# A change to a kernel

A Trainium2 kernel in raw Bass. Each change is traced through the code before it is run; then its result is given, and at the end why.

## The inputs

From the reference program:

~~~python
kernel_name = 'mk_seq_preln_d1_jaxref_r4_d73c2d'
_drawn_inputs = setup_inputs
def setup_inputs(seed: int=0):
    np.random.seed(seed)
    _w = jnp.asarray
    def _L0_attn_setup():
        import jax, jax.numpy as jnp
        import numpy as np
        D_MODEL = 256
        NUM_HEADS = 16
        B, S = (1, 1024)
        key = jax.random.key(seed)
        kx, kq, kk, kv, ko = jax.random.split(key, 5)
        std = (1.0 / D_MODEL) ** 0.5
        def trunc(k):
            return std * jax.random.truncated_normal(k, -3.0, 3.0, (D_MODEL, D_MODEL), dtype=jnp.float32)
        return {'x': jax.random.normal(kx, (B, S, D_MODEL), dtype=jnp.float32), 'W_Q': trunc(kq), 'W_K': trunc(kk), 'W_V': trunc(kv), 'W_O': trunc(ko)}
    _L0_attn_in = _L0_attn_setup()
    def _L0_ffn_setup():
        import jax, jax.numpy as jnp
        import numpy as np
        HIDDEN = 256
        MOE_FF = 128
        SHARED_FF = 704
        NUM_EXPERTS = 16
        TOP_K = 2
        NORM_TOPK = True
        key = jax.random.key(seed)
        ks = jax.random.split(key, 8)
        s = 0.02
        return {'layer_input': jax.random.normal(ks[0], (1, 512, HIDDEN), dtype=jnp.float32), 'gate_w': jax.random.normal(ks[1], (NUM_EXPERTS, HIDDEN), dtype=jnp.float32) * s, 'w_gate_up': jax.random.normal(ks[2], (NUM_EXPERTS, HIDDEN, 2 * MOE_FF), dtype=jnp.float32) * s, 'w_down': jax.random.normal(ks[3], (NUM_EXPERTS, MOE_FF, HIDDEN), dtype=jnp.float32) * s, 'shared_w_gate': jax.random.normal(ks[4], (SHARED_FF, HIDDEN), dtype=jnp.float32) * s, 'shared_w_up': jax.random.normal(ks[5], (SHARED_FF, HIDDEN), dtype=jnp.float32) * s, 'shared_w_down': jax.random.normal(ks[6], (HIDDEN, SHARED_FF), dtype=jnp.float32) * s, 'shared_gate_w': jax.random.normal(ks[7], (1, HIDDEN), dtype=jnp.float32) * s}
    _L0_ffn_in = _L0_ffn_setup()
    _d = {'L0_attn_x': _L0_attn_in['x'], 'L0_attn_W_Q': _L0_attn_in['W_Q'], 'L0_attn_W_K': _L0_attn_in['W_K'], 'L0_attn_W_V': _L0_attn_in['W_V'], 'L0_attn_W_O': _L0_attn_in['W_O'], 'L0_ffn_gate_w': _L0_ffn_in['gate_w'], 'L0_ffn_w_gate_up': _L0_ffn_in['w_gate_up'], 'L0_ffn_w_down': _L0_ffn_in['w_down'], 'L0_ffn_shared_w_gate': _L0_ffn_in['shared_w_gate'], 'L0_ffn_shared_w_up': _L0_ffn_in['shared_w_up'], 'L0_ffn_shared_w_down': _L0_ffn_in['shared_w_down'], 'L0_ffn_shared_gate_w': _L0_ffn_in['shared_gate_w']}
    _x0 = _d['L0_attn_x']
    _d['L0_attn_x'] = jax.random.normal(jax.random.fold_in(jax.random.key(seed), 1), (8, 512, 256), dtype=_x0.dtype)
    del _x0
    return _d
def setup_inputs(seed=0):
    import zlib
    import numpy as np
    out = dict(_drawn_inputs(seed))
    spreads = {}
    factors = {'L0_ffn_gate_w': 7.261,
     'L0_ffn_w_gate_up': 6.734,
     'L0_ffn_w_down': 6.73,
     'L0_ffn_shared_w_gate': 4.117,
     'L0_ffn_shared_w_up': 4.06,
     'L0_ffn_shared_w_down': 4.078,
     'L0_ffn_shared_gate_w': 8.0}
    for name, (base, spread) in spreads.items():
        noise = np.random.default_rng([zlib.crc32(name.encode()), seed]).standard_normal(out[name].shape)
        drawn = base * np.exp(spread * noise) if base else spread * noise
        out[name] = jnp.asarray(drawn.astype(out[name].dtype))
    for name, factor in factors.items():
        out[name] = (out[name] * factor).astype(out[name].dtype)
    return out
~~~

## The kernel

This version passes the check below. Parts that the changes do not touch are left out, as marked.

~~~python
import concourse.bass as bass
from concourse import mybir
from contextlib import ExitStack
P = 128
B, S, D = 8, 512, 256
H, DH = 16, 16
DK = D // P
TB = S // P
NT = B * TB
HU = 8
GH = 4
UNITS = H // HU
GROUPS = HU // GH
STRIP = P // GH
# ... lines 15 to 18 left out
SCALE = float(DH) ** -0.5
HALVES = 2
SLOTS_U = HU // HALVES
PARTS = 4
ROWS = P // HALVES
# ... lines 24 to 54 left out
def steps_of_batch(it):
    before, this, after = it >= 1, it < B, it + 1 < B
# ... lines 57 to 60 left out
    steps += phase_steps(it, 0, this, before, {(0, 1): only(before, ("oT", (old, 1))),
                                               (0, 3): only(after, ("xT", (new, 0)), ("xT", (new, 1))),
                                               (1, 0): only(after, ("Q", (new, 0))),
                                               (1, 1): only(after, ("K", (new, 0))),
                                               (1, 3): only(before, ("PV", (old, 2)))})
    steps += only(before, ("PV", (old, 3))) + only(this, ("mT", (it, 0)))
    steps += only(after, ("Q", (new, 1))) + only(before, ("oT", (old, 2)), ("oT", (old, 3))) + only(after, ("K", (new, 1)))
    steps += phase_steps(it, 1, this, this, {(0, 1): only(before, ("oTT", (old, 0)), ("oTT", (old, 1))),
                                             (0, 3): only(before, ("O", (old, 0)), ("O", (old, 1)), ("moments_x1", old)),
                                             (1, 0): only(after, ("V", (new, 0))) + only(it == B - 1, ("W", 0)),
                                             (1, 1): only(after, ("V", (new, 1))),
                                             (1, 2): only(it + 2 < B, ("moments_x", it + 2)) + only(it == B - 1, ("W", 1)),
                                             (1, 3): only(this, ("PV", (it, 0)))})
    steps += only(it == B - 1, ("W", 2), ("W", 3)) + only(it >= 2, ("R", old - 1))
    steps += only(before, ("x2T", (old, 0)), ("x2T", (old, 1))) + only(this, ("oT", (it, 0)), ("mT", (it, 1)))
    steps += only(before, ("L", (old, 0)), ("L", (old, 1)))
    steps += only(it == B, ("W", 4), ("W", 5), ("R", old))
    return steps
START_STEPS = [("moments_x", 0)] + [(kind, (0, k)) for kind, k in
                                    (("xT", 0), ("xT", 1), ("Q", 0), ("K", 0), ("Q", 1), ("K", 1), ("V", 0), ("V", 1))] + [("moments_x", 1)]
EMPTIED_BY = {"xT": "dve", "Q": "dve", "K": "dve", "max": "dve", "mT": "act", "V": "act", "oT": "dve", "oTT": "dve",
              "O": "dve", "x2T": "act", "L": "dve"}
BANKS_OF = {"S": HALVES, "PV": 1}
SPLIT_STEPS = ("xT", "Q", "K", "oTT")
class Schedule:
    def __init__(self):
        self.batches = [START_STEPS] + [steps_of_batch(it) for it in range(B + 1)]
        self.steps = [step for part in self.batches for step in part]
        self.place = {step: n for n, step in enumerate(self.steps)}
        assert len(self.place) == len(self.steps)
        self.banked = [(*step, n) for step in self.steps for n in range(BANKS_OF.get(step[0], step[0] in EMPTIED_BY))]
        self.banked_place = {step: n for n, step in enumerate(self.banked)}
# ... lines 93 to 104 left out
    def bank(self, kind, which, n=0):
        return self.banked_place[kind, which, n] % BANKS
    def freed(self, kind, which, n=0):
        if kind == "S":
            b, u, g, p = which
            return "exp", HALVES * (PAIRS * (GROUPS * (UNITS * b + u) + g) + p) + n + 1
        if kind == "PV":
            return "copy", UNITS * GROUPS * which[0] + which[1] + 1
        return EMPTIED_BY[kind], self.upto(EMPTIED_BY[kind], kind, which)
    def bank_before(self, kind, which, n=0):
        place = self.banked_place[kind, which, n] - BANKS
        return self.freed(*self.banked[place]) if place >= 0 else None
def is_number(value, *which):
    return isinstance(value, int) and value in which
class Chain:
    def __init__(self, engine, sem):
        self.engine, self.sem, self.n = engine, sem, 0
    def step(self, instruction):
        instruction.then_inc(self.sem, 1)
        self.n += 1
    def wait(self):
        self.engine.wait_ge(self.sem, self.n)
class Ticks(Chain):
# ... lines 128 to 130 left out
    def tick(self):
        if self.n:
            self.wait()
        self.step(self.tiny())
# ... lines 135 to 139 left out
def build_attention(nc, ctx, ident, stacks, projected, w_lo, x, wq, wk, wv, wo, gates, shared_up, shared_down, logits_all, top, index,
                    qk_dram, x1_dram, xn2_dram, xg_dram):
# ... lines 142 to 147 left out
    def sem(name):
        return ctx.enter_context(nc.semaphore(name))
# ... lines 150 to 159 left out
    even = stacks[:, :].rearrange("p (n s t) -> p n s t", n=2 * UNITS, s=SLOTS_U)
    qk = projected[:, :].rearrange("p (u op part t) -> p u op part t", u=UNITS, op=2, part=2)
    qk_sb = [qk[:, u] for u in range(UNITS)]
    q_st = [[even[:, 2 * u], sb(f"q_st{u}", [P, SLOTS_U, S], f32r)] for u in range(UNITS)]
    k_st = [[even[:, 2 * u + 1], sb(f"k_st{u}", [P, SLOTS_U, S], f32r)] for u in range(UNITS)]
    up_parts, down_parts, stage, xn_f, _ = ffn_views(stacks, projected, w_lo)
    chunks = []
    for src, (hi, lo) in ((shared_up, up_parts), (shared_down, down_parts)):
        width = FF if src is shared_up else EW
        for first in range(0, src.shape[1], width):
            cols = slice(first, first + width)
            chunks.append((src[:, cols], hi[:, cols], lo[:, cols]))
    assert len(chunks) == 6
    v_aug = [sb(f"v_aug{n}", [P, TB, H, STRIP], f32) for n in range(2)]
    probs = sb("probs", [P, GROUPS, PAIRS * PAIR], f32)
    wstage = probs[:, 0, 0:4 * DK * D].rearrange("p (n k d) -> p n k d", n=4, k=DK)
    const_rows = probs[0:P // PARTS, 1, 0:2 * SLOTS_U * S].rearrange("p (op n) -> p op n", op=2)
    neg_max = [sb(f"neg_max{u}", [P, TB, HU], f32) for u in range(UNITS)]
    max_row = [sb(f"max_row{u}", [HU, S], f32r) for u in range(UNITS)]
    o_raw = sb("o_raw", [P, 2, S], f32)
    inverse = sb("inverse", [P, TB, GH], f32)
    o_tok = sb("o_tok", [P, TB, D], f32)
    oT_hi, oT_lo = sb("oT_hi", [P, DK, S], f32r), sb("oT_lo", [P, DK, S], f32r)
    x1 = sb("x1", [P, TB, D], f32)
    xn2 = sb("xn2", [P, TB, D], f32)
    x2T = sb("x2T", [P, DK, S], f32)
    stats = [sb(f"stats{n}", [P, TB, 6], f32) for n in range(2)]
    mean_var = [sb(f"mean_var{n}", [P, TB, 2], f32) for n in range(2)]
    rstd = [sb(f"rstd{n}", [P, TB], f32) for n in range(2)]
    pool_scratch, dve_scratch = sb("pool_scratch", [1, 1], f32), sb("dve_scratch", [1, 1], f32)
# ... lines 190 to 195 stand in the diff
    moments_done = [sem(f"moments_done{n}") for n in range(2)]
    rstd_done, xn_done, xn2_done = sem("rstd_done"), sem("xn_done"), sem("xn2_done")
# ... lines 198 to 205 stand in the diff
    emptied = {**freed, "exp": exp_done, "copy": o_copied}
    x1_out, xn2_out = sem("x1_out"), sem("xn2_out")
    shared_in, shared_hi, shared_lo = [sem("shared_in0"), sem("shared_in1")], sem("shared_hi"), sem("shared_lo")
    first_in = sem("first_in")
    dve_chain, pool_chain, dve_ticks, pool_ticks = (sem(n) for n in ("dve_chain", "pool_chain", "dve_ticks", "pool_ticks"))
    x_v = x.rearrange("b (t p) d -> b p t d", p=P)
    x1_v = x1_dram.rearrange("(b t p) d -> b p t d", b=B, p=P)
    xn2_v = xn2_dram.rearrange("(b t p) d -> b p t d", b=B, p=P)
    plan = Schedule()
    Q_PARTS, K_PARTS = (0, 0, 1), (0, 1, 0)
    WRITES_U, READS_U = 6, 2
# ... lines 217 to 223 stand in the diff
        cols = tile[:, u * P:(u + 1) * P]
        return cols.rearrange("p (h d s) -> p h d s", h=HALVES, d=DH) if n < 2 else cols
    def weight_source(n, k, u):
        cols = wstage[:, n, k, u * P:(u + 1) * P]
        return cols.rearrange("p (s h d) -> p h d s", h=HALVES, d=DH) if n < 2 else cols
# ... lines 229 to 244 stand in the diff
                sp.wait_ge(scores_ready, GROUPS * PAIRS * (UNITS * (b - 2) + u + 1))
            for op, dst in enumerate((q_st[u][b % 2], k_st[u][b % 2])):
                sp.dma_start(dst[:, :, :].bitcast(f32), qk_dram[u, op]).then_inc(stack_in[u], 16)
        def max_rows(b, u):
            sp.wait_ge(freed["act"], plan.freed("mT", (b, u))[1])
            for half in range(HALVES):
                row = half * ROWS + PART_M
                sp.dma_start(q_st[u][b % 2][row:row + 1].bitcast(f32).rearrange("o s t -> o (s t)"),
                             max_row[u][half * SLOTS_U:(half + 1) * SLOTS_U, :].bitcast(f32)).then_inc(max_row_in[u], 16)
        def zero_rows(n):
            if n == 0:
                sp.wait_ge(zeros_made, 1)
            sp.dma_start(xg_dram[n * 4:(n + 1) * 4].rearrange("t p d -> p t d"), zeros[:, :].unsqueeze(1).to_broadcast([P, 4, D])).then_inc(zero_rows_out, 16)
        def shared_weights(n):
# ... lines 259 to 265 stand in the diff
        def body(it):
            before, this, after = it >= 1, it < B, it + 1 < B
            if it + 2 < B:
                sp.wait_ge(xn_done, it + 2)
                sp.dma_start(xb[:, :, :], x_v[it + 2]).then_inc(x_in, 16)
            if before:
                if it >= 2:
                    sp.wait_ge(x1_out, 16 * (it - 1))
                    sp.wait_ge(xn2_done, it - 1)
                sp.dma_start(x1[:, :, :], x_v[it - 1]).then_inc(xres_in, 16)
            if after:
                stack_out_of_sbuf(it + 1, 0)
            if this:
                max_rows(it, 0)
            if it == B - 1:
                shared_weights(0)
                shared_weights(1)
                sp.wait_ge(xn2_out, 16)
                sp.dma_start(xn_f, xn2_v[0]).then_inc(first_in, 16)
            if after:
                stack_back(it + 1, 0)
                stack_out_of_sbuf(it + 1, 1)
                stack_back(it + 1, 1)
            if before:
                sp.wait_ge(freed["dve"], plan.freed("O", (it - 1, 1))[1])
                sp.dma_start(x1_v[it - 1], x1[:, :, :]).then_inc(x1_out, 16)
            for n in range(it * 3, min(it * 3 + 3, ZERO_DMAS)):
                zero_rows(n)
            if it == B - 1:
                shared_weights(2)
                shared_weights(3)
            if this:
                max_rows(it, 1)
            if it == B:
                shared_weights(4)
                shared_weights(5)
            if before:
                sp.wait_ge(xn2_done, it)
                sp.dma_start(xn2_v[it - 1], xn2[:, :, :]).then_inc(xn2_out, 16)
        sp.dma_start(xb[:, :, :], x_v[0]).then_inc(x_in, 16)
        for n, w in enumerate((wq, wk, wv, wo)):
            sp.dma_start(wstage[:, n], w).then_inc(weights_in[n], 16)
        sp.dma_start(gates_sb[:, :, :], gates).then_inc(gates_in, 16)
        sp.wait_ge(rows_made, 2)
        for u in range(UNITS):
            for op in range(2):
                sp.dma_start(qk_dram[u, op].rearrange("(hd n) s t -> n hd (s t)", n=PARTS)[PART_M], const_rows[:, op]).then_inc(const_rows_out, 16)
# ... lines 313 to 320 stand in the diff
        sp.wait_ge(xn2_out, 16 * B)
        sp.wait_ge(zero_rows_out, 16 * ZERO_DMAS)
        sp.wait_ge(first_in, 16)
    @block.gpsimd
    def _(pool):
        chain = Chain(pool, pool_chain)
        ticks = Ticks(pool, pool_ticks, lambda: pool.tensor_tensor(out=pool_scratch[:, 0:1], in0=minus_half[0:1, 0:1],
                                                                   in1=minus_half[0:1, 0:1], op=ALU.add))
        def layer_norm(n, source, target, apply=True):
            mv = mean_var[n]
            chain.step(pool.tensor_scalar(out=rstd[n][:, :], in0=mv[:, :, 1], scalar1=EPS, scalar2=None, op0=ALU.add))
            chain.wait()
            power = pool.tensor_tensor(out=rstd[n][:, :], in0=rstd[n][:, :], in1=minus_half[:, :], op=ALU.pow)
            if not apply:
                power.then_inc(rstd_done, 1)
                return
            chain.step(power)
            chain.wait()
            ticks.tick()
            for t in range(TB):
                out = pool.tensor_scalar(out=target[:, t, :], in0=source[:, t, :], scalar1=mv[:, t, 0:1],
                                         scalar2=rstd[n][:, t:t + 1], op0=ALU.subtract, op1=ALU.mult)
            return out
        def masks(b, group):
            G, g = b * UNITS * GROUPS + group, group % GROUPS
            for p in range(PAIRS):
# ... lines 347 to 349 left out
                for first_col, step, number in [[(0, BANK, 2)], [(0, BANK, 2), (3 * P, BANK, 2)], [(0, 2 * P, 4)]][(p >= 2) + (p >= 4)]:
                    diagonal = v.rearrange("p (k n) -> p k n", n=step)[:, :, first_col:first_col + P]
# ... lines 352 to 354 left out
        def norm_x(b):
            pool.wait_ge(moments_done[0], b + 1)
            ticks.tick()
            pool.wait_ge(work_ready, plan.upto("ready", "xT", (b - 1, 1)))
            layer_norm(0, xb, xn).then_inc(xn_done, 1)
        def norm_x1(b):
            pool.wait_ge(moments_done[1], b + 1)
            if b:
                pool.wait_ge(xn2_out, 16 * b)
                pool.wait_ge(work_ready, plan.upto("ready", "x2T", (b - 1, 1)))
            ticks.tick()
            if b < B - 1:
                layer_norm(1, x1, xn2).then_inc(xn2_done, 1)
            else:
                layer_norm(1, x1, xn2, apply=False)
        chain.step(pool.memset(minus_half[:, :], -0.5))
        chain.step(pool.memset(ident[:, :], 0.0))
        chain.step(pool.memset(ident16[:, :], 0.0))
        chain.step(pool.memset(mask16[:, :], 0.0))
        chain.wait()
        for m in (ident, ident16):
            chain.step(pool.affine_select(out=m[:, :], in_=m[:, :], compare_op=ALU.not_equal, fill=1.0, base=0,
                                          pattern=[[-1, P]], channel_multiplier=1))
        chain.step(pool.affine_select(out=mask16[:, :], in_=mask16[:, :], compare_op=ALU.is_ge, fill=NEG, base=0,
                                      pattern=[[-1, P]], channel_multiplier=1))
# ... lines 380 to 389 stand in the diff
            pool.wait_ge(shared_hi, n + 1)
            pool.tensor_tensor(out=lo, in0=stage[:, n % 2, 0:hi.shape[1]], in1=hi.bitcast(f32), op=ALU.subtract).then_inc(shared_lo, 1)
        for it in range(B + 1):
            if it + 1 < B:
                norm_x(it + 1)
            if it >= 1:
                masks(it - 1, 2)
                masks(it - 1, 3)
            if it < B:
                masks(it, 0)
            if it >= 1:
                norm_x1(it - 1)
            if it == B - 1:
                shared_lower(0)
                shared_lower(1)
            if it < B:
                masks(it, 1)
            if it == B - 1:
                shared_lower(2)
                shared_lower(3)
        shared_lower(4)
        shared_lower(5)
    @block.scalar
    def _(act):
        def split_weights(n):
            act.wait_ge(weights_in[n], 16)
            for k in range(DK):
                for u in range(UNITS):
                    act.activation(weight_view(w_hi[:, n, k], n, u), weight_source(n, k, u), ACT.Copy).then_inc(w_hi_made, 1)
        def step(kind, which):
            if kind in EMPTIED_BY and kind not in ("max", "oT", "O", "L"):
                act.wait_ge(work_ready, plan.upto("ready", kind, which))
                bank = ps_w[:, plan.bank(kind, which), :]
            if kind == "xT":
# ... lines 424 to 433 stand in the diff
                b, u = which
                if b:
                    act.wait_ge(max_row_in[u], rows_ready(b - 1))
                act.activation(max_row[u][:, :], bank[0:HU, :], ACT.Copy).then_inc(freed["act"], 1)
            elif kind == "V":
                b, n = which
                act.activation(v_aug[b % 2][:, 2 * n:2 * n + 2, :, 0:DH], bank.rearrange("p (t h d) -> p t h d", t=2, h=H), ACT.Copy)\
                   .then_inc(freed["act"], 1)
            elif kind == "x2T":
                act.activation(x2T[:, which[1], :], bank, ACT.Copy).then_inc(freed["act"], 1)
            elif kind == "S":
                b, u, g, p = which
                G = GROUPS * (UNITS * b + u) + g
                if p == 0 and G >= GROUPS:
                    act.wait_ge(pv_done, G - GROUPS + 1)
                act.wait_ge(scores_ready, PAIRS * G + p + 1)
                for half in range(HALVES):
                    act.activation(probs[:, g, p * PAIR + half * BANK:p * PAIR + (half + 1) * BANK],
                                   ps_w[:, plan.bank(kind, which, half), :], ACT.Exp).then_inc(exp_done, 1)
            elif kind == "PV":
                b, group = which
                G = UNITS * GROUPS * b + group
                act.wait_ge(pv_done, G + 1)
                if G >= 2:
                    act.wait_ge(work_ready, plan.upto("ready", "oT", ((G - 2) // (UNITS * GROUPS), (G - 2) % (UNITS * GROUPS))))
                act.activation(o_raw[:, G % 2, :], ps_w[:, plan.bank(kind, which), :], ACT.Copy).then_inc(o_copied, 1)
            elif kind == "W":
                hi = chunks[which][1]
                act.wait_ge(shared_in[which % 2], 16 * (which // 2 + 1))
                act.activation(hi, stage[:, which % 2, 0:hi.shape[1]], ACT.Copy).then_inc(shared_hi, 1)
        for n in range(4):
            split_weights(n)
        for part in plan.batches:
            for kind, which in part:
                step(kind, which)
    @block.vector
    def _(dve):
        ticks = Ticks(dve, dve_ticks, lambda: dve.memset(dve_scratch[:, :], 0.0))
        chain = Chain(dve, dve_chain)
# ... lines 473 to 477 left out
        def moments(n, source):
            for t in range(TB):
                chain.step(dve.bn_stats(out=stats[n][:, t, :], in_=source[:, t, :]))
            chain.wait()
# ... lines 482 to 485 left out
        def lower(kind, which, hi_part, lo_part, scale=1.0):
            dve.wait_ge(hi_done, plan.upto("hi", kind, which))
            dve.scalar_tensor_tensor(out=lo_part, in0=ps_w[:, plan.bank(kind, which), :], scalar=scale,
                                     in1=hi_part.bitcast(f32), op0=ALU.mult, op1=ALU.subtract).then_inc(freed["dve"], 1)
        def step(kind, which):
            if kind in ("max", "oT", "O", "L"):
                dve.wait_ge(work_ready, plan.upto("ready", kind, which))
                bank = ps_w[:, plan.bank(kind, which), :]
            if kind == "xT":
                lower(kind, which, xT_hi[:, which[1], :], xT_lo[:, which[1], :])
            elif kind == "Q":
                lower(kind, which, qk_sb[which[1]][:, 0, 0, :], qk_sb[which[1]][:, 0, 1, :], SCALE)
            elif kind == "K":
                lower(kind, which, qk_sb[which[1]][:, 1, 0, :], qk_sb[which[1]][:, 1, 1, :])
            elif kind == "oTT":
                lower(kind, which, oT_hi[:, which[1], :], oT_lo[:, which[1], :])
            elif kind == "max":
                b, u, n, half = which
                qt, heads = MAX_JOBS[n]
                width, first = (qt + 1) * P, half * SLOTS_U + heads[0]
                dve.tensor_reduce(out=neg_max[u][:, qt, first:first + len(heads)],
                                  in_=bank[:, 0:len(heads) * width].rearrange("p (h n) -> p h n", h=len(heads)),
                                  axis=AX.X, op=ALU.max, negate=True).then_inc(freed["dve"], 1)
            elif kind == "oT":
                dve.wait_ge(freed["dve"], plan.before("dve", kind, which))
                v = bank.rearrange("p (t h c) -> p t h c", t=TB, h=GH)
                chain.step(dve.reciprocal(inverse[:, :, :], v[:, :, :, DH]))
                chain.wait()
                head = which[1] * GH
                dve.tensor_tensor(out=o_tok[:, :, head * DH:(head + GH) * DH].rearrange("p t (h d) -> p t h d", h=GH), in0=v[:, :, :, 0:DH],
                                  in1=inverse[:, :, :].unsqueeze(3).to_broadcast([P, TB, GH, DH]), op=ALU.mult).then_inc(freed["dve"], 1)
            elif kind == "O":
# ... lines 518 to 520 left out
                dve.tensor_tensor(out=x1[:, 2 * n:2 * n + 2, :], in0=bank.rearrange("p (t d) -> p t d", t=2),
                                  in1=x1[:, 2 * n:2 * n + 2, :], op=ALU.add).then_inc(freed["dve"], 1)
            elif kind == "moments_x":
                dve.wait_ge(x_in, 16 * (which + 1))
                moments(0, xb)
            elif kind == "moments_x1":
                dve.wait_ge(freed["dve"], plan.freed("O", (which, 1))[1])
                moments(1, x1)
                if which == B - 1:
                    dve.wait_ge(rstd_done, 2)
                    normalised(1, x1, xn2, xn2_done)
            elif kind == "L":
                b, n = which
                dve.tensor_copy(logits_all[:, b * TB + 2 * n:b * TB + 2 * n + 2, :],
                                bank[:, 0:2 * LOGITS].rearrange("p (t e) -> p t e", t=2)).then_inc(freed["dve"], 1)
            elif kind == "R":
                dve.wait_ge(freed["dve"], plan.freed("L", (which, 1))[1])
                for t in range(which * TB, (which + 1) * TB):
                    chain.step(dve.max(out=top[:, t, :], in_=logits_all[:, t, 0:E]))
                chain.wait()
                for t in range(which * TB, (which + 1) * TB):
                    chain.step(dve.max_index(out=index[:, t, :], in_max=top[:, t, :], in_values=logits_all[:, t, 0:E]))
        def split_weights(n):
            for k in range(DK):
                for u in range(UNITS):
# ... lines 546 to 551 stand in the diff
        dve.wait_ge(rstd_done, 1)
        normalised(0, xb, xn, xn_done)
        for n in range(2, 4):
            split_weights(n)
        for kind, which in START_STEPS[1:]:
            step(kind, which)
        for part in plan.batches[1:]:
            for kind, which in part:
                step(kind, which)
    @block.tensor
    def _(pe):
        def bank_for(kind, which, n=0):
            if (earlier := plan.bank_before(kind, which, n)) is not None:
                pe.wait_ge(emptied[earlier[0]], earlier[1])
            return ps_w[:, plan.bank(kind, which, n), :]
        def transposed(kind, which, source):
            out, k = bank_for(kind, which), which[1]
            for t in range(TB):
                made = pe.transpose(out[:, t * P:(t + 1) * P], source[:, t, k * P:(k + 1) * P], ident[:, :])
            made.then_inc(work_ready, 1)
        def project_qk(kind, which):
            out, n, u = bank_for(kind, which), ("Q", "K").index(kind), which[1]
            cols = slice(u * P, (u + 1) * P)
            for k in range(DK):
                made = exact_product(pe, out, (w_hi[:, n, k, cols], w_lo[:, n, k, cols]), (xT_hi[:, k, :], xT_lo[:, k, :]),
                                     start=k == 0, stop=k == DK - 1)
            made.then_inc(work_ready, 1)
        def project_tokens(kind, which, parts, n):
            out = bank_for(kind, which)
            for t in (2 * which[1], 2 * which[1] + 1):
                for k in range(DK):
                    made = exact_product(pe, out[:, (t % 2) * D:(t % 2 + 1) * D], tuple(v[:, k, t * P:(t + 1) * P] for v in parts),
                                         (w_hi[:, n, k, :], w_lo[:, n, k, :]), start=k == 0, stop=k == DK - 1)
            made.then_inc(work_ready, 1)
        def max_pair(b, u, n):
# ... lines 587 to 593 stand in the diff
                    rows = slice(half * ROWS, (half + 1) * ROWS)
                    pe.matmul(outs[half][:, i * width:(i + 1) * width], q_st[u][b % 2][rows, slot, qt * P:(qt + 1) * P],
                              k_st[u][b % 2][rows, slot, 0:width], start=i == 0, stop=False)
            for out in outs:
                blocks = out[:, 0:len(heads) * width].rearrange("p (h n) -> p h n", h=len(heads))[:, :, width - P:width]
                pe.matmul(blocks, ident16[:, :], mask16[:, :].unsqueeze(1).to_broadcast([P, len(heads), P]), start=False, stop=True)\
                  .then_inc(work_ready, 1)
        def score_pair(b, u, g, p):
            outs = [bank_for("S", (b, u, g, p), half) for half in range(HALVES)]
            if g == 0 and p == 0:
                pe.wait_ge(max_row_in[u], rows_ready(b))
            for kt in range(TB):
                for hh in range(GH):
                    pair, col, width = block_of(hh, kt)
                    if pair == p:
                        slot, half = divmod(g * GH + hh, HALVES)
                        rows = slice(half * ROWS, (half + 1) * ROWS)
                        made = pe.matmul(outs[half][:, col % BANK:col % BANK + width], k_st[u][b % 2][rows, slot, kt * P:(kt + 1) * P],
                                         q_st[u][b % 2][rows, slot, kt * P:S], start=True, stop=True)
            made.then_inc(scores_ready, 1)
        def p_v(b, group):
            G, g = UNITS * GROUPS * b + group, group % GROUPS
            out = bank_for("PV", (b, group))
            pe.wait_ge(mask_done, PAIRS * (G + 1))
            for kt in range(TB):
                for hh in range(GH):
                    pair, col, width = block_of(hh, kt)
                    made = pe.matmul(out[hh * STRIP:(hh + 1) * STRIP, kt * P:S], v_aug[b % 2][:, kt, group * GH + hh, :],
                                     probs[:, g, pair * PAIR + col:pair * PAIR + col + width], start=kt == 0, stop=kt == TB - 1)
            made.then_inc(pv_done, 1)
        def max_rows(b, u):
            out = bank_for("mT", (b, u))
            pe.wait_ge(freed["dve"], plan.freed("max", (b, u, len(MAX_JOBS) - 1, HALVES - 1))[1])
# ... lines 627 to 629 left out
        def step(kind, which):
# ... lines 631 to 634 left out
            elif kind in ("Q", "K"):
                if kind == "Q" and which[1] == 0:
                    pe.wait_ge(freed["dve"], plan.freed("xT", (which[0], 1))[1])
# ... lines 638 to 647 left out
            elif kind == "PV":
                b, group = which
                if group == 0:
                    pe.wait_ge(freed["act"], plan.freed("V", (b, 1))[1])
                p_v(b, group)
            elif kind == "oT":
                G = UNITS * GROUPS * which[0] + which[1]
# ... lines 655 to 657 left out
                    made = pe.transpose(out[:, t * P:(t + 1) * P], o_raw[:, G % 2, t * P:(t + 1) * P], ident[:, :])
                made.then_inc(work_ready, 1)
            elif kind == "oTT":
                if which[1] == 0:
                    pe.wait_ge(freed["dve"], plan.freed("oT", (which[0], 3))[1])
                transposed(kind, which, o_tok)
            elif kind == "O":
                if which[1] == 0:
                    pe.wait_ge(freed["dve"], plan.freed("oTT", (which[0], 1))[1])
                project_tokens(kind, which, (oT_hi, oT_lo), 3)
            elif kind == "x2T":
                if which[1] == 0:
                    pe.wait_ge(xn2_done, which[0] + 1)
                transposed(kind, which, xn2)
            elif kind == "L":
                if which[1] == 0:
                    pe.wait_ge(freed["act"], plan.freed("x2T", (which[0], 1))[1])
                out = bank_for(kind, which)
                for t in (2 * which[1], 2 * which[1] + 1):
                    for k in range(DK):
                        made = pe.matmul(out[:, (t % 2) * LOGITS:(t % 2 + 1) * LOGITS], x2T[:, k, t * P:(t + 1) * P], gates_sb[:, k, :],
# ... lines 679 to 684 stand in the diff
            if (kind, which) == ("V", (0, 0)):
                pe.wait_ge(w_lo_made, 4 * DK * UNITS)
            step(kind, which)
        for part in plan.batches[1:]:
            for kind, which in part:
                step(kind, which)
FF = 704
FT = (FF + P - 1) // P
FF_LAST = FF - (FT - 1) * P
F = 128
EW = DK * 2 * F + D
UP_COLS, DOWN_COLS = DK * 2 * FF, FT * D
MOE_TILES = (2 * B * S + E * (P - 1)) // P
MOE_TILES += -MOE_TILES % 4
MOE_TILES += -MOE_TILES % 8
TILE_PAIRS = MOE_TILES // 2
FOUR = 4
assert TILE_PAIRS % FOUR == 0
X_BANK, UP_BANK, H_BANK, Y_BANK = 0, 2, 4, 6
RANK_BANK, COUNT_BANK = 6, 7
RANK_READ = 4
SLOTS = MOE_TILES * P
HALF = B // 2
PER = E // HALF
assert PER % 2 == 0 and PER == TB
def ffn_views(stacks, projected, w_lo):
    up_hi, up_lo, down_hi = stacks[:, 0:UP_COLS], stacks[:, UP_COLS:2 * UP_COLS], stacks[:, 2 * UP_COLS:2 * UP_COLS + DOWN_COLS]
    down_lo = w_lo[:, 0:3].rearrange("p n k d -> p (n k d)")
    stage, rows, others = (projected[:, a:b].bitcast(mybir.dt.float32)
                           for a, b in ((0, 2 * EW), (2 * EW, 2 * EW + TB * D), (2 * EW + TB * D, 2 * EW + 2 * TB * D)))
    return ((up_hi, up_lo), (down_hi, down_lo), stage.rearrange("p (two n) -> p two n", two=2),
            rows.rearrange("p (t d) -> p t d", t=TB), others.rearrange("p (t d) -> p t d", t=TB))
def build_ffn(nc, ctx, stacks, projected, w_lo, logits_all, top, index, slots, experts_of_four, weight, gate, x1_dram, xn2_dram, xg_dram, yg_dram, y1_dram,
# ... lines 718 to 722 left out
    def sem(name):
        return ctx.enter_context(nc.semaphore(name))
    (up_hi, up_lo), (down_hi, down_lo), stage, xn, x1 = ffn_views(stacks, projected, w_lo)
    ex = sb("ex", [P, E, 2, EW], f32r)
    places, first = {}, 2 * EW + 2 * TB * D
    for name, size in (("iota_e", E), ("iota_t", MOE_TILES), ("index_f", NT * 2), ("args", 2 * NT), ("exps", 2 * NT), ("total", E),
                       ("tiles_f", E), ("tiles_to", E), ("tiles_from", E), ("base", E), ("slot_f", 2 * NT), ("expert_f", MOE_TILES)):
        places[name] = projected[:, first:first + size].bitcast(f32)
        first += size
# ... lines 732 to 773 left out
    rows = lambda d: d.rearrange("(b t p) d -> b p t d", p=P, t=TB)
    x1_v, xn2_v, y1_v = rows(x1_dram), rows(xn2_dram), rows(y1_dram)
# ... lines 776 to 792 left out
    def expert(e, part, lo, hi):
        return ex[:, e, part, lo:hi] if isinstance(e, int) else ex[:, bass.ds(e, 1), part, lo:hi].rearrange("p o n -> p (o n)")
# ... lines 795 to 798 left out
    def _(sp):
# ... lines 800 to 859 left out
        sp.wait_ge(x1_left, 16 * B)
    @block.gpsimd
    def _(pool):
# ... lines 863 to 878 left out
        for n in range(NT):
# ... lines 880 to 882 left out
            if t == 3 and 1 <= b < B - 1:
# ... lines 884 to 973 left out
    def _(dve):
        chain = Chain(dve, routing_steps)
        def do(instruction):
            chain.step(instruction)
            chain.wait()
# ... lines 979 to 981 left out
        def choices():
            do(dve.tensor_copy(index_f[:, :, :], index[:, :, 0:2]))
            dve.wait_ge(consts_done, 5)
            for c in range(2):
                chain.step(dve.tensor_tensor(out=hot[:, c], in0=iota_e[:, :].unsqueeze(1).to_broadcast([P, NT, E]),
                                             in1=index_f[:, :, c].unsqueeze(2).to_broadcast([P, NT, E]), op=ALU.is_equal))
            chain.wait()
            dve.tensor_tensor(out=both[:, :, :], in0=hot[:, 0], in1=hot[:, 1], op=ALU.add).then_inc(choices_ready, 1)
        def weights():
# ... lines 991 to 993 left out
            chain.step(dve.tensor_copy(weight[:, 0, :], args[:, 0, :]))
            chain.step(dve.tensor_tensor(out=weight[:, 1, :], in0=exps[:, 0, :], in1=args[:, 0, :], op=ALU.mult))
            chain.step(dve.tensor_copy(gate[:, :], args[:, 1, :]))
        def places_in_expert():
            dve.wait_ge(counts_ready, 1)
            chain.step(dve.tensor_copy(rank, ps[:, RANK_BANK, :].rearrange("p (t e) -> p t e", t=NT)))
            dve.tensor_copy(counts, ps[:, COUNT_BANK, :].rearrange("p (t e) -> p e t", t=NT)).then_inc(counts_left, 1)
            dve.wait_ge(counts_left, 1)
            chain.wait()
# ... lines 1003 to 1017 left out
        def chosen_slots():
            for c in range(2):
                chain.step(dve.tensor_tensor(out=hot[:, c], in0=hot[:, c], in1=slot_of, op=ALU.mult))
            chain.wait()
            for c in range(2):
                chain.step(dve.tensor_reduce(out=slot_f[:, c, :], in_=hot[:, c], axis=AX.X, op=ALU.add))
            chain.wait()
            dve.tensor_copy(slots[:, :, :], slot_f[:, :, :]).then_inc(slots_ready, 1)
        def experts_of_tiles():
            some = MOE_TILES // 2
            for first in (0, some):
                do(dve.tensor_tensor(out=passed, in0=iota_t[:, first:first + some].unsqueeze(2).to_broadcast([P, some, E]),
                                     in1=tiles_to[:, :].unsqueeze(1).to_broadcast([P, some, E]), op=ALU.is_ge))
                do(dve.tensor_reduce(out=expert_f[:, first:first + some], in_=passed, axis=AX.X, op=ALU.add))
# ... lines 1032 to 1147 left out
    def _(pe):
# ... lines 1149 to 1162 left out
        def shared(b, more):
            pe.wait_ge(xT_split, (b + 1) * DK)
            for j in range(FT):
                pe.wait_ge(h_done, b * FT + max(j - 1, 0))
                for i in range(2 if j < FT - 1 else 1):
                    col = (2 * j + i) * P
                    for k in range(DK):
                        at = slice(k * 2 * FF + col, k * 2 * FF + col + P)
# ... lines 1171 to 1204 left out
        def gate_and_up(q, n, chosen):
            pe.wait_ge(m_xT_split, q + 1)
            for i in range(2 * DK):
                t, k = divmod(i, DK)
                last = exact_product(pe, ps[:, UP_BANK + n % 2, t * 2 * F:(t + 1) * 2 * F],
                                     tuple(v[:, n % 2, i * P:(i + 1) * P] for v in (xgT_hi, xgT_lo)),
                                     tuple(expert(chosen[t], part, k * 2 * F, (k + 1) * 2 * F) for part in range(2)),
# ... lines 1212 to 1218 left out
        def project_down(q, n, chosen):
# ... lines 1220 to 1222 left out
            for t in range(2):
                last = exact_product(pe, ps[:, Y_BANK + n % 2, t * D:(t + 1) * D],
                                     tuple(v[:, n % 2, t * P:(t + 1) * P] for v in (hT_hi, hT_lo)),
                                     tuple(expert(chosen[t], part, DK * 2 * F, EW) for part in range(2)), start=True, stop=True)
# ... lines 1227 to 1263 left out
def block_program(nc, x, wq, wk, wv, wo, gates, shared_up, shared_down, experts, out):
    f32, i32 = mybir.dt.float32, mybir.dt.int32
    dram = lambda name, shape: nc.dram_tensor(name, shape, f32).ap()
    x1_dram, xn2_dram, y1_dram = (dram(n, [B * S, D]) for n in ("x1_dram", "xn2_dram", "y1_dram"))
    qk_dram = dram("qk_dram", [UNITS, 2, P, SLOTS_U, S])
    xg_dram, yg_dram = (dram(n, [MOE_TILES, P, D]) for n in ("xg_dram", "yg_dram"))
    with ExitStack() as whole:
        sb = lambda name, shape, dt: whole.enter_context(nc.sbuf_tensor(name, shape, dt))
# ... lines 1272 to 1276 left out
        stacks, projected = sb("stacks", [P, 2 * UNITS * SLOTS_U * S], mybir.dt.float32r), sb("projected", [P, UNITS * 4 * S], mybir.dt.float32r)
        w_lo = sb("w_lo", [P, 4, DK, D], mybir.dt.float32r)
        with ExitStack() as ctx:
            build_attention(nc, ctx, ident, stacks, projected, w_lo, x, wq, wk, wv, wo, gates, shared_up, shared_down, logits_all, top, index,
                            qk_dram, x1_dram, xn2_dram, xg_dram)
# ... lines 1282 to 1284 left out
def kernel(L0_attn_x, L0_attn_W_Q, L0_attn_W_K, L0_attn_W_V, L0_attn_W_O, L0_ffn_gate_w, L0_ffn_w_gate_up, L0_ffn_w_down,
# ... lines 1286 to 1306 left out
    out = nc.dram_tensor("out", (B, S, D), mybir.dt.float32, kind="ExternalOutput").ap()
# ... lines 1308 to 1310 left out
~~~

## The check

Each version is built for the chip and then run in the instruction-level simulator with its race detector on. The run must end, and the outputs must be finite and agree with the reference within bounds. A version can fail by a data race, a semaphore race, a deadlock, NaN or inf, wrong values, a read of memory that it has not written, or a refusal by the build. The simulator fills memory that was never written with NaN and refuses most reads of bytes that still belong to an earlier tile. The race detector takes semaphore waits and drains, with what follows from them, as order. Queue order serves between TensorE's matmuls and transposes, except in the row-tile case below; on another engine it does not order a compute instruction's write after an earlier compute instruction's read, whatever the distance. It also counts as data races, when nothing orders them, two engines on one PSUM bank and 32-partition quadrant, reads included; two matmuls from different row tiles of one tiling mode into one bank and quadrant; and two Pool instructions in which different Q7 cores both read or both write the same 16 partitions, the cores being counted from each operand's start partition. A wait on an engine's compute instruction covers its earlier compute instructions. Most reads of SBUF or PSUM bytes last written under another tensor's name are refused, padding included.

## Change 1, to the kernel above

~~~diff
--- before.py
+++ after.py
@@ -190,6 +190,7 @@
     ps_w = ps("ps_w", [P, BANKS, BANK])
     weights_in, gates_in = [sem(f"weights_in{n}") for n in range(4)], sem("gates_in")
     w_hi_made, w_lo_made = sem("w_hi_made"), sem("w_lo_made")
+    ones_made = sem("ones_made")
     zeros_made, rows_made, const_rows_out = sem("zeros_made"), sem("rows_made"), sem("const_rows_out")
     zero_rows_out = sem("zero_rows_out")
     x_in, xres_in = sem("x_in"), sem("xres_in")
@@ -198,8 +199,9 @@
     work_ready = sem("work_ready")
     freed = {"act": sem("freed_by_act"), "dve": sem("freed_by_dve")}
     hi_done = sem("hi_done")
-    stack_out = sem("stack_out")
+    stack_out, keys_out = sem("stack_out"), [sem(f"keys_out{u}") for u in range(UNITS)]
     stack_in = [sem(f"stack_in{u}") for u in range(UNITS)]
+    first_in_two = [[sem(f"first_in{u}{n}") for n in range(2)] for u in range(UNITS)]
     max_row_in = [sem(f"max_row_in{u}") for u in range(UNITS)]
     scores_ready, exp_done, mask_done = sem("scores_ready"), sem("exp_done"), sem("mask_done")
     pv_done, o_copied = sem("pv_done"), sem("o_copied")
@@ -217,7 +219,10 @@
     POOL_CONSTS = 9
     ZERO_DMAS = MOE_TILES // 4
     def stacks_ready(b):
-        return 16 * READS_U * (b + 1)
+        return 16 * READS_U * b
+    def stacks_out(b, u):
+        first = 16 * len(Q_PARTS)
+        return first * (u + 1) if b == 0 else first * UNITS + 16 * WRITES_U * (UNITS * (b - 1) + u + 1)
     def rows_ready(b):
         return 16 * HALVES * (b + 1)
     def weight_view(tile, n, u):
@@ -229,16 +234,30 @@
     block = ctx.enter_context(nc.Block())
     @block.sync
     def _(sp):
+        def first_stack_out(u):
+            sp.wait_ge(freed["dve"], plan.freed("Q", (0, u))[1])
+            rows = qk_dram[u, 0].rearrange("(hd n) s t -> hd s n t", n=PARTS)
+            for n, part in enumerate(Q_PARTS):
+                sp.dma_start(rows[:, :, n, :], qk_sb[u][:, 0, part].bitcast(f32)).then_inc(stack_out, 16)
+        def first_stack_back(u):
+            sp.wait_ge(stack_out, stacks_out(0, u))
+            sp.wait_ge(keys_out[u], 16 * len(K_PARTS))
+            if u == 0:
+                sp.wait_ge(const_rows_out, 32 * UNITS)
+            for first in (0, SLOTS_U // 2):
+                some = slice(first, first + SLOTS_U // 2)
+                for op, dst in enumerate((q_st[u][0], k_st[u][0])):
+                    sp.dma_start(dst[:, some, :].bitcast(f32), qk_dram[u, op][:, some, :]).then_inc(first_in_two[u][first > 0], 16)
         def stack_out_of_sbuf(b, u):
             sp.wait_ge(freed["dve"], plan.freed("K", (b, u))[1])
-            if b:
+            if b >= 2:
                 sp.wait_ge(stack_in[u], stacks_ready(b - 1))
             for op, parts in enumerate((Q_PARTS, K_PARTS)):
                 rows = qk_dram[u, op].rearrange("(hd n) s t -> hd s n t", n=PARTS)
                 for n, part in enumerate(parts):
                     sp.dma_start(rows[:, :, n, :], qk_sb[u][:, op, part].bitcast(f32)).then_inc(stack_out, 16)
         def stack_back(b, u):
-            sp.wait_ge(stack_out, 16 * WRITES_U * (UNITS * b + u + 1))
+            sp.wait_ge(stack_out, stacks_out(b, u))
             if b == 0 and u == 0:
                 sp.wait_ge(const_rows_out, 32 * UNITS)
             if b >= 2:
@@ -259,7 +278,7 @@
             src, hi, _ = chunks[n]
             if n == 0:
                 sp.wait_ge(scores_ready, GROUPS * PAIRS * UNITS * (B - 1))
-                sp.wait_ge(stack_out, 16 * WRITES_U * UNITS * B)
+                sp.wait_ge(stack_out, stacks_out(B - 1, UNITS - 1))
             if n >= 2:
                 sp.wait_ge(shared_lo, n - 1)
             sp.dma_start(stage[:, n % 2, 0:src.shape[1]], src).then_inc(shared_in[n % 2], 16)
@@ -313,8 +332,8 @@
         sp.wait_ge(xn_done, 1)
         sp.dma_start(xb[:, :, :], x_v[1]).then_inc(x_in, 16)
         for u in range(UNITS):
-            stack_out_of_sbuf(0, u)
-            stack_back(0, u)
+            first_stack_out(u)
+            first_stack_back(u)
         for it in range(B + 1):
             body(it)
         sp.wait_ge(x1_out, 16 * B)
@@ -380,10 +399,6 @@
         pool.wait_ge(moments_done[0], 1)
         ticks.tick()
         layer_norm(0, xb, xn, apply=False)
-        pool.memset(const_rows[:, 0], 0.0).then_inc(rows_made, 1)
-        pool.memset(const_rows[:, 1], 1.0).then_inc(rows_made, 1)
-        for n in range(2):
-            chain.step(pool.memset(v_aug[n][:, :, :, DH:STRIP], 1.0))
         pool.memset(zeros[:, :], 0.0).then_inc(zeros_made, 1)
         def shared_lower(n):
             _, hi, lo = chunks[n]
@@ -424,10 +439,16 @@
                 act.activation(xT_hi[:, which[1], :], bank, ACT.Copy).then_inc(hi_done, 1)
             elif kind == "Q":
                 if which[0]:
-                    act.wait_ge(stack_out, 16 * WRITES_U * (UNITS * (which[0] - 1) + which[1] + 1))
+                    act.wait_ge(stack_out, stacks_out(which[0] - 1, which[1]))
+                    act.wait_ge(keys_out[which[1]], 16 * len(K_PARTS))
                 act.activation(qk_sb[which[1]][:, 0, 0, :], bank, ACT.Copy, scale=SCALE).then_inc(hi_done, 1)
             elif kind == "K":
                 act.activation(qk_sb[which[1]][:, 1, 0, :], bank, ACT.Copy).then_inc(hi_done, 1)
+                if which[0] == 0:
+                    act.wait_ge(freed["dve"], plan.freed("K", which)[1])
+                    rows = qk_dram[which[1], 1].rearrange("(hd n) s t -> hd s n t", n=PARTS)
+                    for n, part in enumerate(K_PARTS):
+                        act.dma_start(rows[:, :, n, :], qk_sb[which[1]][:, 1, part].bitcast(f32)).then_inc(keys_out[which[1]], 16)
             elif kind == "oTT":
                 act.activation(oT_hi[:, which[1], :], bank, ACT.Copy).then_inc(hi_done, 1)
             elif kind == "mT":
@@ -546,6 +567,10 @@
                     dve.wait_ge(w_hi_made, (n * DK + k) * UNITS + u + 1)
                     dve.tensor_tensor(out=weight_view(w_lo[:, n, k], n, u), in0=weight_source(n, k, u),
                                       in1=weight_view(w_hi[:, n, k], n, u).bitcast(f32), op=ALU.subtract).then_inc(w_lo_made, 1)
+        dve.memset(const_rows[:, 0], 0.0).then_inc(rows_made, 1)
+        dve.memset(const_rows[:, 1], 1.0).then_inc(rows_made, 1)
+        for n in range(2):
+            dve.memset(v_aug[n][:, :, :, DH:STRIP], 1.0).then_inc(ones_made, 1)
         step("moments_x", 0)
         for n in range(2):
             split_weights(n)
@@ -587,7 +612,9 @@
             qt, heads = MAX_JOBS[n]
             width = (qt + 1) * P
             outs = [bank_for("max", (b, u, n, half)) for half in range(HALVES)]
-            if n == 0:
+            if b == 0 and n in (0, 5):
+                pe.wait_ge(first_in_two[u][n > 0], 32)
+            if b and n == 0:
                 pe.wait_ge(stack_in[u], stacks_ready(b))
             for i, slot in enumerate(heads):
                 for half in range(HALVES):
@@ -679,6 +706,7 @@
                                          start=k == 0, stop=k == DK - 1)
                 made.then_inc(work_ready, 1)
         pe.wait_ge(pool_chain, 7)
+        pe.wait_ge(ones_made, 2)
         pe.wait_ge(w_lo_made, 2 * DK * UNITS)
         pe.wait_ge(gates_in, 16)
         for kind, which in START_STEPS:
~~~

### Trace

1. Inventory, in diff order.
 - New semaphores: `ones_made`, `keys_out[u]`, `first_in_two[u][n]`.
 - `stacks_ready(b)` drops one batch; `stacks_out(b, u)` replaces the `stack_out` formula.
 - SP gains `first_stack_out` and `first_stack_back` on `qk_dram`, `q_st[u][0]` and `k_st[u][0]`. The guard in `stack_out_of_sbuf` goes from `if b:` to `if b >= 2:`.
 - `shared_weights(0)` uses `stacks_out`; the batch 0 calls are replaced.
 - Pool loses the memsets of `const_rows` and `v_aug`; DVE gains them.
 - ACT waits for more before Q, and issues the batch 0 K DMAs.
 - PE waits on `first_in_two` in `max_pair` for batch 0, and on `ones_made`.

2. Do the moved memsets leave a reader behind? SP still executes `sp.wait_ge(rows_made, 2)`, and the two DVE memsets give 2. `v_aug` columns 16:32 get ones on DVE, `ones_made` reaches 2, and PE waits for 2 before any step. ACT writes columns 0:16 of each strip, which is disjoint. Both operands are float32 in SBUF, which DVE may write. `const_rows` lies in group 1 of `probs` and `wstage` in group 0, so these do not overlap.

3. Does Pool lose a count? The four constant memsets and three selects give 7, which is the value PE waits for. Both steps and waits use the `Chain` object's own `n`, so its waits shrink with the steps. The printed `POOL_CONSTS = 9` has no printed user. The chain has 8 after the first layer norm and 10 after `norm_x(1)`, so 9 is reachable. For `rstd[0]`, `norm_x(1)` waits for `moments_done[0]` at 2, which follows DVE's `wait_ge(rstd_done, 1)`. The removed memsets carried no needed order there.

4. Counts for `stack_out`. `Q_PARTS` has 3 entries, so unit 0 gives 48 and unit 1 gives 96. `stacks_out(0,0)` = 48 and `stacks_out(0,1)` = 96. SP waits for 48 before issuing unit 1's writes, so no mixing occurs. In batch 1, unit 0 adds 6·16: 96 + 96 = 192, equal to `stacks_out(1,0)`. Batch 7, unit 1 gives 96 + 96·14 = 1440, the total issued. These close.

5. Counts for `stack_in[u]` and `first_in_two`. `stack_back(b,u)` runs for b = 1 to 7 with two DMAs each, so batch b ends at 32b, and `stacks_ready(b)` = 32b. In batch 0 each `first_in_two[u][n]` gets two DMAs, exactly the 32 awaited. The Trainium skill's DMA page says only the full increment means that all data landed; every wait here is for a full count.

6. ACT's K DMAs. ACT waits for `freed["dve"]` of K(0,u); DVE needs only `hi_done`, incremented by the activation already issued, so there is no cycle. The DMAs read `qk_sb[u][:, 1, ...]`. Before batch 1 overwrites them, ACT in Q(1,u) waits for `keys_out[u]` at 48, all three DMAs. K(1,u) on ACT comes later, and DVE's lower part follows its `hi_done`. `first_stack_back` also waits for 48 before the reads. ACT may issue HWDGE DMAs. Closed.

7. Constant rows: SP waits for `const_rows_out` at 64, which is four DMAs, before unit 0's read-back, and unit 1's comes later on SP. The exps into `probs` group 1 follow scores, which follow those reads. Closed.

8. Slots 2 and 3 in `max_pair`: the second wait is at `n == 5`. `MAX_JOBS` is left out. Four slots at widths 128, 256, 384 and 512 fit in 1 + 2 + 4 + 4 = 11 jobs, and an order with five jobs on slots 0 and 1 first is possible. It cannot be confirmed from the printed lines.

9. Which accesses lose the old `stack_in` wait at b = 1? `first_stack_back(u)` reads `qk_dram[u, op]` by DMA, and `stack_out_of_sbuf(1,u)` writes the same DRAM rows. Formerly `sp.wait_ge(stack_in[u], stacks_ready(0))` = 32 stood between them. Now only the wait for `freed["dve"]` of K(1,u) does. Does it imply that the reads finished?

10. Unit 0: K(1,0) sits at place (1,1) of batch 0's first phase. With five pairs per group (5120 score columns over 1024) that is the seventh of ten places, against eleven max jobs. If roughly one job goes with each place, PE has passed n = 5 and so awaited both `first_in_two[0]` semaphores. PE's K matmul, `work_ready`, DVE and SP then chain the order. Unit 0 appears closed, `phase_steps` being left out.

11. Unit 1: the printed line `steps += only(after, ("Q", (new, 1))) + ... + only(after, ("K", (new, 1)))` comes before `phase_steps(it, 1, this, this, ...)`. `mT(it,0)` follows phase 0 and `mT(it,1)` follows phase 1; with flags (this, before) then (this, this), the max jobs of unit 1 belong to phase 1. So PE issues K(1,1) before any `max(0,1,n)`, the only place that waits on `first_in_two[1]`.

12. Is there another path? Between the read-back and `stack_out_of_sbuf(1,1)`, SP waits for `xn_done` 2, K(1,0), `mT(0,0)`, `stack_out` 192 and K(1,1). ACT in Q(1,1) waits for `stack_out` 96 and `keys_out[1]` 48, which are writes into DRAM, not reads out of it. None follows from `first_in_two[1]`. All four read-back DMAs of unit 1 are unordered with the six writes of batch 1.

13. Does sharing the SP queue help? K read-back was preceded by writes from ACT, but both read-back and rewrite are on SP. The Trainium skill's DMA page says that nothing orders DMAs across the 16 engines and that the completion semaphore is the ordering available.

14. Weighing. Counts, operands and the memset move hold. The one open access is the write of `qk_dram[1]` for batch 1 over batch 0's unfinished reads. In time it would probably land well after, so values would likely be right, but the missing order is the same on every schedule. The forecast is a data race in DRAM, with some doubt from the left-out `phase_steps`.

Verdict before the run: it fails with a data race (chance of passing: 14 in 100).

### Result

The version passed the check. It also gave the right result on a Trainium2 chip.

## Why change 1 passed

A near version failed with a semaphore race:

~~~text
SemaphoreRace: SP (I-70) waits for semaphore $123 stack_out >= 96, which can be met by SP (I-66) (incremented it to 16), SP (I-67) (incremented it to 32), SP (I-68) (incremented it to 48), Activation (I-1379) (incremented it to 64), Activation (I-1380) (incremented it to 80), Activation (I-1381) (incremented it to 96) and also by SP (I-68) (incremented it to 48), Activation (I-1379) (incremented it to 64), Activation (I-1380) (incremented it to 80), Activation (I-1381) (incremented it to 96), Activation (I-1387) (incremented it to 112), Activation (I-1388) (incremented it to 128): on hardware the wait may pass after either.
~~~

From that version to this one (the hunks that bear on the fault; one other is left out):

~~~diff
--- before.py
+++ after.py
@@ -200,5 +200,5 @@
     freed = {"act": sem("freed_by_act"), "dve": sem("freed_by_dve")}
     hi_done = sem("hi_done")
-    stack_out = sem("stack_out")
+    stack_out, keys_out = sem("stack_out"), [sem(f"keys_out{u}") for u in range(UNITS)]
     stack_in = [sem(f"stack_in{u}") for u in range(UNITS)]
     first_in_two = [[sem(f"first_in{u}{n}") for n in range(2)] for u in range(UNITS)]
@@ -221,4 +221,7 @@
     def stacks_ready(b):
         return 16 * READS_U * b
+    def stacks_out(b, u):
+        first = 16 * len(Q_PARTS)
+        return first * (u + 1) if b == 0 else first * UNITS + 16 * WRITES_U * (UNITS * (b - 1) + u + 1)
     def rows_ready(b):
         return 16 * HALVES * (b + 1)
@@ -238,5 +241,6 @@
                 sp.dma_start(rows[:, :, n, :], qk_sb[u][:, 0, part].bitcast(f32)).then_inc(stack_out, 16)
         def first_stack_back(u):
-            sp.wait_ge(stack_out, 16 * WRITES_U * (u + 1))
+            sp.wait_ge(stack_out, stacks_out(0, u))
+            sp.wait_ge(keys_out[u], 16 * len(K_PARTS))
             if u == 0:
                 sp.wait_ge(const_rows_out, 32 * UNITS)
@@ -254,5 +258,5 @@
                     sp.dma_start(rows[:, :, n, :], qk_sb[u][:, op, part].bitcast(f32)).then_inc(stack_out, 16)
         def stack_back(b, u):
-            sp.wait_ge(stack_out, 16 * WRITES_U * (UNITS * b + u + 1))
+            sp.wait_ge(stack_out, stacks_out(b, u))
             if b == 0 and u == 0:
                 sp.wait_ge(const_rows_out, 32 * UNITS)
@@ -436,5 +440,6 @@
             elif kind == "Q":
                 if which[0]:
-                    act.wait_ge(stack_out, 16 * WRITES_U * (UNITS * (which[0] - 1) + which[1] + 1))
+                    act.wait_ge(stack_out, stacks_out(which[0] - 1, which[1]))
+                    act.wait_ge(keys_out[which[1]], 16 * len(K_PARTS))
                 act.activation(qk_sb[which[1]][:, 0, 0, :], bank, ACT.Copy, scale=SCALE).then_inc(hi_done, 1)
             elif kind == "K":
@@ -444,5 +449,5 @@
                     rows = qk_dram[which[1], 1].rearrange("(hd n) s t -> hd s n t", n=PARTS)
                     for n, part in enumerate(K_PARTS):
-                        act.dma_start(rows[:, :, n, :], qk_sb[which[1]][:, 1, part].bitcast(f32)).then_inc(stack_out, 16)
+                        act.dma_start(rows[:, :, n, :], qk_sb[which[1]][:, 1, part].bitcast(f32)).then_inc(keys_out[which[1]], 16)
             elif kind == "oTT":
                 act.activation(oT_hi[:, which[1], :], bank, ACT.Copy).then_inc(hi_done, 1)
~~~

The easiest break is DRAM reuse: `first_stack_back(1)` reads `qk_dram[1]`, and `stack_out_of_sbuf(1, 1)` rewrites it with `if b >= 2:` skipping the old wait. Between them SP runs `stack_back(1, 0)`, whose `sp.wait_ge(stack_out, stacks_out(b, u))` waits for 96 + 96 = 192. Its last six DMAs were issued on SP after the read-back. By the Trainium skill's DMA page, each engine's increment is a strongly ordered write, landing only after that engine's earlier writes. Read-back (128 partitions) and write-out (32 by 128) each use 16 engines by its rule for k, so 192 covers the read-back. This is the likely closure; no message names the pair. For unit 0, the wait for 96 in `first_stack_back(1)` does the same.

The near version shows what the separate semaphores prevent. There ACT's K DMAs incremented `stack_out` too, and SP waited for 96 for unit 0. ACT goes on to K(0,1) without waiting for that SP wait or for the increments it counts, so Activation (I-1387) and (I-1388) could supply counts in place of unit 0's own. Now `keys_out[u]` takes three DMAs of one unit, awaited at 48, and `stack_out` has only SP's increments: 48, then 96, with unit 1's issued after the wait for 48.

The trace in hindsight. Step 12 went wrong. It listed "`stack_out` 192" among SP's waits, then concluded that "All four read-back DMAs of unit 1 are unordered". It assumed that a wait reaches only the DMAs incrementing that semaphore. The order of calls in `body(0)`, `stack_back(it + 1, 0)` before `stack_out_of_sbuf(it + 1, 1)`, together with the page's strongly ordered increment, would have shown the path.

Step 13 cited that nothing orders DMAs across engines, but did not ask what a full count proves on each of the 16 engines when both DMAs use them all. Issue order alone puts a later write after an earlier read only within one ring, and orders nothing across engines; the awaited later completion covers all 16. Step 9's "Now only the wait for `freed["dve"]` of K(1,u) does" overlooked these same `stack_out` waits, and step 14 rested on step 12 when it called the rewrite of `qk_dram[1]` open and forecast a data race.

Step 10 closed unit 0 on a guessed job rate, although `first_stack_back(1)` waits for `stacks_out(0, 1)` = 96 after the unit 0 read-back was issued. Step 4's counts are right, but it did not name the sharing hazard that `keys_out` removes.

To carry over. When a DMA reuse loses its direct wait, check whether a later DMA of the same queue, on all the same SDMA engines, was awaited at its full count before the reuse. When DMAs move to another issuing engine, check that no wait's threshold can be met by increments of the other engine that are ordered neither after the wait nor after the increments it counts.
